# A change to a kernel

A Trainium2 kernel in Tile for eight cores. Each change is traced through the code before it is run; then its result is given, and at the end why.

## The inputs

From the reference program:

~~~python
kernel_name = 'mk_cond_resid_d4_seqx_r4_c06ce8'
~~~

The reference program's inputs, by name, type and shape, before any split over the cores:

~~~text
x: bfloat16 [32, 256, 256]
cond_1024: bfloat16 [32, 256]
L0_cond_W_z: bfloat16 [256, 256]
L0_cond_U_z: bfloat16 [256, 256]
L0_cond_C_z: bfloat16 [256, 256]
L0_cond_b_z: bfloat16 [256]
L0_cond_W_r: bfloat16 [256, 256]
L0_cond_U_r: bfloat16 [256, 256]
L0_cond_C_r: bfloat16 [256, 256]
L0_cond_b_r: bfloat16 [256]
L0_cond_W: bfloat16 [256, 256]
L0_cond_U: bfloat16 [256, 256]
L0_cond_C: bfloat16 [256, 256]
L0_cond_b: bfloat16 [256]
L1_cond_W: bfloat16 [256, 512]
L1_cond_b: bfloat16 [256]
L1_cond_alpha: bfloat16 [256]
L2_cond_W_f: bfloat16 [256, 256]
L2_cond_b_f: bfloat16 [256]
L2_cond_W_i: bfloat16 [256, 256]
L2_cond_b_i: bfloat16 [256]
L2_cond_W_h: bfloat16 [256, 256]
L2_cond_b_h: bfloat16 [256]
L3_cond_base_up: bfloat16 [256, 256]
L3_cond_base_down: bfloat16 [256, 256]
L3_cond_ln_gamma: bfloat16 [256]
L3_cond_ln_beta: bfloat16 [256]
L3_cond_W1: bfloat16 [256, 256]
L3_cond_bias1: bfloat16 [256]
L3_cond_W2: bfloat16 [256, 8192]
L3_cond_bias2: bfloat16 [8192]
~~~

## The kernel

This version passes the check below.

~~~python
from contextlib import ExitStack, nullcontext
from concourse import bass, mybir
from concourse.masks import make_identity
from concourse.replica_groups import CoreAddress, get_dma_mask_from_physical, logical_to_physical_core_id
AF = mybir.ActivationFunctionType
OP = mybir.AluOpType
BF = mybir.dt.bfloat16
F32 = mybir.dt.float32
NB, T, D = 4, 256, 256
EPS2 = 1e-8
RSQRT2 = 0.7071067811865476
NBT, NFT = 28, 12
NL1 = 4
def input_shard_spec():
    s = ("core_a", "core_b", "hbm")
    return {"x": (s, None, None), "L3_cond_W2": (None, s), "L3_cond_bias2": (s,)}
def kernel(tc, ins, outs):
    nc = tc.nc
    out = outs[0]
    V, S, G, PE = nc.vector, nc.scalar, nc.gpsimd, nc.tensor
    with tc.sbuf_pool(name="wp", bufs=1) as wp, tc.sbuf_pool(name="st", bufs=1) as st, tc.sbuf_pool(
        name="tp", bufs=2
    ) as tp, tc.psum_pool(name="pp", bufs=7) as pp, tc.psum_pool(name="pa", bufs=1) as pa:
        def ps(dt=F32):
            return pp.tile([128, 512 if dt is F32 else 1024], dt, name="ps", tag="ps")
        def ps2():
            return ps()[:].rearrange("p (b t) -> p b t", b=2)
        def tmp(name):
            return tp.tile([128, 2, T], BF, name=name, tag="b", bufs=NBT)
        def tmpf(name):
            return tp.tile([128, 2, T], F32, name=name, tag="f", bufs=NFT)
        acts = []
        def act(*a, **k):
            acts.append(S.activation(*a, **k))
        def act_copy(o, i):
            acts.append(S.copy(o, i))
        def loadw(name, eng, cols=D):
            t = wp.tile([128, 2, cols], BF, name="w_" + name)
            eng.dma_start(out=t[:], in_=ins[name].rearrange("(k p) c -> p k c", p=128))
            return t
        S.preload_act_table_set("sigmoid_and_others")
        warm = wp.tile([128, 512], BF, name="warm")
        V.memset(warm[:], 0.0)
        scratch = ps()
        for _ in range(12):
            PE.matmul(scratch[:], warm[:, 0:128], warm[:], start=True, stop=True)
        ident = wp.tile([128, 128], BF, name="ident")
        make_identity(nc, ident[:])
        rowsA = wp.tile([8, D], BF, name="rowsA")
        rowsB = wp.tile([128, D], BF, name="rowsB")
        G.memset(rowsB[:], 0.0)
        xin = wp.tile([128, NB, 2, D], BF, name="xin")
        def load_row(dst, i, name, eng):
            eng.dma_start(out=dst[i : i + 1, :], in_=ins[name].rearrange("(o d) -> o d", o=1))
        condall = wp.tile([32, D], BF, name="condall")
        for b in range(0, NB, 2):
            nc.sync.dma_start(out=xin[:, b : b + 2], in_=ins["x"][b : b + 2].rearrange("b (h p) d -> p b h d", p=128))
        pid = nc.sync.partition_id()
        nc.sync.dma_start(out=rowsA[0:4, :], in_=ins["cond_1024"][bass.ds(pid * NB, NB), :])
        Wz = loadw("L0_cond_W_z", nc.scalar)
        for i, n in enumerate(("L0_cond_b_z", "L0_cond_b_r", "L0_cond_b")):
            load_row(rowsA, 4 + i, n, nc.gpsimd)
        Wh = loadw("L0_cond_W", nc.scalar)
        Cz = loadw("L0_cond_C_z", nc.sync)
        Ch = loadw("L0_cond_C", nc.scalar)
        Wr = loadw("L0_cond_W_r", nc.sync)
        Cr = loadw("L0_cond_C_r", nc.scalar)
        Uz = loadw("L0_cond_U_z", nc.sync)
        Uh = loadw("L0_cond_U", nc.scalar)
        Ur = loadw("L0_cond_U_r", nc.sync)
        nc.gpsimd.dma_start(out=condall[:], in_=ins["cond_1024"][:, :])
        vecs = ["L1_cond_b", "L1_cond_alpha", "L2_cond_b_f", "L2_cond_b_i", "L2_cond_b_h", "L3_cond_ln_gamma",
                "L3_cond_ln_beta", "L3_cond_bias1"]
        for i, n in enumerate(vecs):
            load_row(rowsB, i, n, nc.sync)
        W1 = loadw("L3_cond_W1", nc.sync)
        L1W = loadw("L1_cond_W", nc.sync, 512)
        bias2 = wp.tile([128, 8], BF, name="bias2")
        nc.sync.dma_start(out=bias2[:], in_=ins["L3_cond_bias2"].rearrange("(m r) -> m r", r=8))
        W2 = loadw("L3_cond_W2", nc.sync, 1024)
        BD = loadw("L3_cond_base_down", nc.sync)
        BU = loadw("L3_cond_base_up", nc.sync)
        L2W = [loadw("L2_cond_" + n, nc.sync) for n in ("W_f", "W_i", "W_h")]
        vecT = wp.tile([128, 2, 16], F32, name="vecT")
        condT = wp.tile([128, 2, 4], BF, name="condT")
        BZ, BR, BH, B1, AL, BFG, BI, BHH, GA, BE, BB1 = 4, 5, 6, 8, 9, 10, 11, 12, 13, 14, 15
        def vec(i, e):
            return vecT[:, e, i : i + 1]
        def vectors(rows, n, at):
            p = ps(BF)
            for e in range(2):
                PE.transpose(p[:, e * 8 : e * 8 + n], rows[0:n, e * 128 : (e + 1) * 128], ident[0:n, 0:n])
            pv = p[:, 0:16].rearrange("p (e n) -> p e n", e=2)
            V.tensor_copy(vecT[:, :, at : at + n], pv[:, :, 0:n])
            if at == 0:
                V.tensor_copy(condT[:], pv[:, :, 0:4])
        xT = wp.tile([128, NB, 2, T], BF, name="xT")
        def xtrans(b):
            p = ps(BF)
            for e in range(2):
                for h in range(2):
                    PE.transpose(p[:, e * 256 + h * 128 : e * 256 + (h + 1) * 128], xin[:, b, h, e * 128 : (e + 1) * 128], ident[:])
            V.tensor_copy(xT[:, b], p[:, 0:512].rearrange("p (e t) -> p e t", e=2))
        v0 = wp.tile([128, 3, 2, 4], F32, name="v0")
        def cond0(m):
            C, bi = ((Cz, BZ), (Cr, BR), (Ch, BH))[m]
            pv = ps()
            for e in range(2):
                for k in range(2):
                    PE.matmul(pv[:, e * 4 : e * 4 + 4], C[:, k, e * 128 : (e + 1) * 128], condT[:, k], start=k == 0, stop=k == 1)
            for e in range(2):
                V.tensor_scalar(v0[:, m, e, :], pv[:, e * 4 : e * 4 + 4], vec(bi, e), None, op0=OP.add)
        xtrans(0)
        vectors(rowsA, 7, 0)
        cond0(0)
        cond0(2)
        xtrans(1)
        cond0(1)
        xtrans(2)
        xtrans(3)
        E2 = range(2)
        hbuf = [[st.tile([128, 2, 258], BF, name=f"h0_{b}_{i}") for i in range(2)] for b in range(NB)]
        for b in range(NB):
            for i in range(2):
                G.memset(hbuf[b][i][:, :, 0:1], 0.0)
        proj = [[None] * 3 for _ in range(NB)]
        rcur = [None] * NB
        hcur = [None] * NB
        flag = wp.tile([128, 2, NB], F32, name="flag")
        def sttile(name, b):
            return st.tile([128, 2, T], BF, name=f"{name}_{b}", tag=f"{name}_{b}")
        def one_minus(z):
            omz = tmpf("omz")
            G.tensor_scalar(omz[:], z[:], -1.0, 1.0, op0=OP.mult, op1=OP.add)
            return omz
        def scan_stage(z, hh, omz, hn):
            zhh = tmp("zhh")
            V.tensor_tensor(zhh[:], z[:], hh[:], op=OP.mult)
            for e in E2:
                V.tensor_tensor_scan(hn[:, e, 1:257], omz[:, e], zhh[:, e], 0.0, op0=OP.mult, op1=OP.add)
        def l0_first(b):
            got = {}
            for m, W, fn in ((0, Wz, AF.Sigmoid), (2, Wh, AF.Tanh), (1, Wr, AF.Sigmoid)):
                p = ps2()
                for e in E2:
                    for k in range(2):
                        PE.matmul(p[:, e], W[:, k, e * 128 : (e + 1) * 128], xT[:, b, k], start=k == 0, stop=k == 1)
                a = proj[b][m] = sttile(f"proj{m}", b)
                if m == 0:
                    dst = tmp("z")
                else:
                    dst = sttile("r" if m == 1 else "hh", b)
                got[m] = dst
                if m == 1:
                    for e in E2:
                        act(a[:, e], p[:, e], AF.Identity, bias=v0[:, m, e, b : b + 1])
                else:
                    V.tensor_tensor(a[:], p, v0[:, m, :, b : b + 1].to_broadcast([128, 2, T]), op=OP.add)
                act(dst[:], a[:], fn)
                if m == 0:
                    omz = one_minus(dst)
                if m == 2:
                    scan_stage(got[0], dst, omz, hbuf[b][0])
            rcur[b], hcur[b] = got[1], got[2]
            yield
        def gate_mm(b, m, U, rhs):
            p = ps2()
            PE.matmul(p, ident[:], proj[b][m][:], start=True, stop=False)
            for e in E2:
                for k in range(2):
                    PE.matmul(p[:, e], U[:, k, e * 128 : (e + 1) * 128], rhs[:, k, 0:T], start=False, stop=e == 1 and k == 1)
            return p
        def l0_iter(b, it, kind, last=False):
            hp = hbuf[b][(it + 1) % 2]
            hn = hbuf[b][it % 2]
            if kind == "F":
                act(rcur[b][:], gate_mm(b, 1, Ur, hp), AF.Sigmoid)
                yield
            rh, z = tmp("rh"), tmp("z")
            if kind != "Z":
                V.tensor_tensor(rh[:], rcur[b][:], hp[:, :, 0:T], op=OP.mult)
            act(z[:], gate_mm(b, 0, Uz, hp), AF.Sigmoid)
            omz = one_minus(z)
            yield
            if kind != "Z":
                act(hcur[b][:], gate_mm(b, 2, Uh, rh), AF.Tanh)
                yield
            scan_stage(z, hcur[b], omz, hn)
            yield
            if last:
                d = tmp("dif")
                G.tensor_tensor(d[:], hn[:, :, 1:257], hp[:, :, 1:257], op=OP.subtract)
                act(d[:], d[:], AF.Square, accum_out=flag[:, 0, b : b + 1])
        L1T = wp.tile([128, 4, D], BF, name="L1T")
        BUT = wp.tile([128, 2, D], BF, name="BUT")
        L2T = wp.tile([128, 3, 2, D], BF, name="L2T")
        leakd = wp.tile([128, 2, 128], mybir.dt.float16, name="leakd")
        leak = wp.tile([128, 2], F32, name="leak")
        lk = wp.tile([128, 2, 2], F32, name="lk")
        def wtrans(dst, src, cbs):
            p = ps(BF)
            for i, cb in enumerate(cbs):
                for o in range(2):
                    PE.transpose(p[:, i * 256 + o * 128 : i * 256 + (o + 1) * 128], src[:, o, cb * 128 : (cb + 1) * 128], ident[:])
            act_copy(dst, p[:, 0 : 256 * len(cbs)].rearrange("p (c o) -> p c o", o=256))
        def prep1():
            vectors(rowsB, 8, 8)
            wtrans(L1T[:], L1W, range(4))
            for e in range(2):
                V.tensor_scalar(leak[:, e : e + 1], vec(AL, e), -1.0, 1.0, op0=OP.mult, op1=OP.add)
                G.tensor_scalar(leakd[:, e], ident[:], leak[:, e : e + 1], None, op0=OP.mult)
                V.tensor_scalar(lk[:, e, 0:1], vec(AL, e), 0.0, 2.0, op0=OP.max, op1=OP.min)
                V.tensor_scalar(lk[:, e, 0:1], lk[:, e, 0:1], -1.0, 1.0, op0=OP.mult, op1=OP.add)
                V.tensor_scalar(lk[:, e, 1:2], lk[:, e, 0:1], -1.0, None, op0=OP.mult)
        def prep2():
            for m in range(3):
                wtrans(L2T[:, m], L2W[m], range(2))
            wtrans(BUT[:], BU, range(2))
        WD = st.tile([128, NB, 2, D], BF, name="WD")
        WU = st.tile([128, NB, 2, D], BF, name="WU")
        ad = {}
        def adapters_1():
            c4 = wp.tile([32, D], F32, name="c4")
            s4 = wp.tile([32, 8], F32, name="s4")
            rows2 = wp.tile([32, D], BF, name="rows2")
            V.tensor_reduce(s4[:, 0:1], condall[:], axis=mybir.AxisListType.X, op=OP.add)
            V.tensor_scalar(s4[:, 1:2], s4[:, 0:1], 1.0 / D, None, op0=OP.mult)
            V.tensor_scalar(c4[:], condall[:], s4[:, 1:2], None, op0=OP.subtract)
            sq = wp.tile([32, D], F32, name="sq")
            V.tensor_tensor(sq[:], c4[:], c4[:], op=OP.mult)
            V.tensor_reduce(s4[:, 2:3], sq[:], axis=mybir.AxisListType.X, op=OP.add)
            V.tensor_scalar(s4[:, 3:4], s4[:, 2:3], 1.0 / D, 1e-5, op0=OP.mult, op1=OP.add)
            G.memset(s4[:, 4:5], -0.5)
            G.tensor_tensor(s4[:, 5:6], s4[:, 3:4], s4[:, 4:5], op=OP.pow)
            V.tensor_scalar(rows2[:], c4[:], s4[:, 5:6], None, op0=OP.mult)
            p = ps(BF)
            for e in range(2):
                PE.transpose(p[:, e * 32 : e * 32 + 32], rows2[:, e * 128 : (e + 1) * 128], ident[0:32, 0:32])
            cT = wp.tile([128, 2, 32], BF, name="cT")
            for e in range(2):
                V.tensor_scalar(cT[:, e], p[:, e * 32 : e * 32 + 32], vec(GA, e), vec(BE, e), op0=OP.mult, op1=OP.add)
            p = ps()
            u = wp.tile([128, 2, 32], F32, name="u")
            er = wp.tile([128, 2, 32], F32, name="er")
            hT = wp.tile([128, 2, 32], BF, name="hT")
            for e in range(2):
                for k in range(2):
                    PE.matmul(p[:, e * 32 : e * 32 + 32], W1[:, k, e * 128 : (e + 1) * 128], cT[:, k], start=k == 0, stop=k == 1)
                V.tensor_scalar(u[:, e], p[:, e * 32 : e * 32 + 32], vec(BB1, e), None, op0=OP.add)
            act(er[:], u[:], AF.Erf, scale=RSQRT2)
            V.scalar_tensor_tensor(hT[:], er[:], 1.0, u[:], op0=OP.add, op1=OP.mult)
            ad["hT"] = hT
        wt = wp.tile([128, 8, 32], BF, name="wt")
        def adapters_2(cc):
            p = pa.tile([128, 512], F32, name="pa")
            W2v = W2[:].rearrange("p k (m r) -> p k m r", r=8)
            for r in range(8):
                for k in range(2):
                    PE.matmul(p[:, r * 32 : r * 32 + 32], W2v[:, k, :, r], ad["hT"][:, k], start=k == 0, stop=k == 1)
            snd = wp.tile([128, 8, 32], BF, name="snd")
            V.scalar_tensor_tensor(
                snd[:].rearrange("p s (b r) -> p r (s b)", r=8),
                p[:, 0:256].rearrange("p (r c) -> p r c", r=8),
                0.5,
                bias2[:].unsqueeze(2).to_broadcast([128, 8, 32]),
                op0=OP.mult,
                op1=OP.add,
            )
            cc.remote_dma_broadcast_einops(wt[:], snd[:], remote_sem=cc.sems[0], rearrange="R P S F -> S P R F")
            cc.wait_inc(cc.sems[0], 16, acquire=[wt[:]])
        def adapters_3():
            p = ps(BF)
            for g in range(8):
                PE.transpose(p[0:32, g * 128 : (g + 1) * 128], wt[:, g], ident[:])
            fac = wp.tile([32, 4, D], BF, name="fac")
            V.tensor_copy(fac[:], p[0:32, :].rearrange("p (q d) -> p q d", q=4))
            mask = wp.tile([32, NB], F32, name="mask")
            V.tensor_reduce(mask[:], ident[0:32, 0:32].rearrange("p (b r) -> p b r", r=8), axis=mybir.AxisListType.X, op=OP.add)
            ad["fac"], ad["mask"] = fac, mask
        def adapters_4(b):
            fac, mask = ad["fac"], ad["mask"]
            lm = tp.tile([32, 2, D], BF, name="lm")
            V.tensor_scalar(lm[:], fac[:, 1:3], mask[:, b : b + 1], None, op0=OP.mult)
            p = ps2()
            for e in range(2):
                PE.matmul(p[:, e], lm[:, 1, e * 128 : (e + 1) * 128], fac[:, 3], start=True, stop=True)
            V.tensor_tensor(WD[:, b], p, BD[:], op=OP.add)
            p = ps2()
            for e in range(2):
                PE.matmul(p[:, e], lm[:, 0, e * 128 : (e + 1) * 128], fac[:, 0], start=True, stop=True)
            V.tensor_tensor(WU[:, b], p, BUT[:], op=OP.add)
        x1 = [None] * NB
        x2 = [None] * NB
        pz1 = [None] * NB
        slope = [None] * NB
        last_step = [None] * NB
        hb1 = [[st.tile([128, 2, 258], BF, name=f"h1_{b}_{i}") for i in range(2)] for b in range(NB)]
        def add_bias(p, i, e):
            PE.matmul(p[:, e], rowsB[:, e * 128 : (e + 1) * 128], ident[:, i - 8 : i - 7].to_broadcast([128, T]), start=True, stop=False)
        def set_slope(b, y):
            sl = slope[b] = sttile("sl", b)
            act(sl[:], y, AF.Square)
            for e in E2:
                G.tensor_scalar(sl[:, e], sl[:, e], lk[:, e, 1:2], lk[:, e, 0:1], op0=OP.mult, op1=OP.add)
        def newton(b, i, gx, new_slope, last):
            hp = hb1[b][i % 2]
            hn = hb1[b][(i + 1) % 2]
            p = ps2()
            PE.matmul(p, ident[:], gx[:], start=True, stop=False)
            for e in E2:
                PE.matmul(p[:, e], leakd[:, e], hp[:, e, 1:257], start=False, stop=e == 1)
            y = tmp("y")
            act(y[:], p, AF.Tanh)
            yield
            if new_slope:
                set_slope(b, y[:])
            rho = tmp("rho")
            V.tensor_tensor(rho[:], y[:], hp[:, :, 2:258], op=OP.subtract)
            yield
            de = tmp("de")
            for e in E2:
                V.tensor_tensor_scan(de[:, e], slope[b][:, e], rho[:, e], 0.0, op0=OP.mult, op1=OP.add)
            V.tensor_tensor(hn[:, :, 2:258], hp[:, :, 2:258], de[:], op=OP.add)
            if last:
                last_step[b] = de
            yield
        def l1_first(b, h0):
            x1[b] = sttile("r", b)
            V.tensor_tensor(x1[b][:], xT[:, b], h0[:, :, 1:257], op=OP.add)
            for i in range(2):
                G.tensor_copy(hb1[b][i][:, :, 1], condT[:, :, b])
            p = ps2()
            for e in E2:
                add_bias(p, B1, e)
                for k in range(2):
                    PE.matmul(p[:, e], L1T[:, 2 + k, e * 128 : (e + 1) * 128], x1[b][:, k], start=False, stop=k == 1)
            yield
            pz1[b] = sttile("proj2", b)
            g = tmp("g")
            act(g[:], p, AF.Sigmoid)
            act_copy(pz1[b][:], p)
            yield
            gx = tmp("gx")
            V.tensor_tensor(gx[:], g[:], x1[b][:], op=OP.mult)
            act(hb1[b][0][:, :, 2:258], gx[:], AF.Tanh)
            yield
            yield from newton(b, 0, gx, True, False)
        def l1_iter(b, i, kind, last):
            hp = hb1[b][i % 2]
            if kind == "P":
                set_slope(b, hp[:, :, 2:258])
            p = ps2()
            PE.matmul(p, ident[:], pz1[b][:], start=True, stop=False)
            for e in E2:
                for k in range(2):
                    PE.matmul(p[:, e], L1T[:, k, e * 128 : (e + 1) * 128], hp[:, k, 1:257], start=False, stop=e == 1 and k == 1)
            g = tmp("g")
            act(g[:], p, AF.Sigmoid)
            yield
            gx = tmp("gx")
            V.tensor_tensor(gx[:], g[:], x1[b][:], op=OP.mult)
            yield
            yield from newton(b, i, gx, kind == "N", last)
        x3 = [None] * NB
        zer = wp.tile([128, T], BF, name="zer")
        V.memset(zer[:], 0.0)
        epsb = wp.tile([128, 1], F32, name="epsb")
        V.memset(epsb[:], EPS2)
        tri = wp.tile([128, T], BF, name="tri")
        G.memset(tri[:], 1.0)
        G.affine_select(out=tri[:], in_=tri[:], compare_op=OP.is_ge, fill=0.0, base=0, pattern=[[1, T]], channel_multiplier=-1)
        l2s = {}
        order = {}
        def l2_gates(b):
            h1 = hb1[b][NL1 % 2]
            x2[b] = sttile("proj0", b)
            V.tensor_tensor(x2[b][:], x1[b][:], h1[:, :, 2:258], op=OP.add)
            f, ig, sm = tmpf("fg"), tmpf("ig"), tmpf("sm")
            n = tmp("n")
            for m, dst, bi, fn in ((0, f, BFG, AF.Sigmoid), (1, ig, BI, AF.Sigmoid), (2, n, BHH, AF.Identity)):
                p = ps2()
                for e in E2:
                    add_bias(p, bi, e)
                    for k in range(2):
                        order["gates"] = PE.matmul(p[:, e], L2T[:, m, k, e * 128 : (e + 1) * 128], x2[b][:, k], start=False, stop=k == 1)
                with tc.issue_after(order["bar"].ins) if "bar" in order else nullcontext():
                    act(dst[:], p, fn)
                if m == 1:
                    G.tensor_tensor(sm[:], f[:], ig[:], op=OP.add)
            l2s[b] = (f, ig, n, sm)
        def l2_eps(b):
            f, ig, n, sm = l2s[b]
            t, fe = tmpf("t"), tmpf("fe")
            G.tensor_scalar(t[:], sm[:], EPS2, EPS2 * EPS2, op0=OP.mult, op1=OP.add)
            G.tensor_tensor(fe[:], f[:], t[:], op=OP.add)
            l2s[b] = (fe, ig, n, sm)
        def l2_ln(bs):
            with ExitStack() as stack:
                for i in acts[-24:]:
                    stack.enter_context(tc.issue_after(i.ins))
                pre = S.preload_act_table_set("natural_log_exp_and_others")
            with tc.issue_after(pre.ins):
                for b in bs:
                    ln = tmpf("ln")
                    act(ln[:], l2s[b][3][:], AF.Ln, bias=epsb[:])
                    l2_eps(b)
                    act(l2s[b][3][:], ln[:], AF.Exp, scale=-1.0)
            order["bar"] = acts[-1]
        def l2_scan(b):
            fn, ig, n, rc = l2s[b]
            V.tensor_tensor(fn[:], fn[:], rc[:], op=OP.mult)
            nw = tmp("nw")
            G.tensor_tensor(nw[:], ig[:], rc[:], op=OP.mult)
            V.tensor_tensor(nw[:], nw[:], n[:], op=OP.mult)
            sf, q = tmp("sf"), tmp("q")
            for e in E2:
                V.tensor_tensor_scan(sf[:, e, ::-1], fn[:, e, ::-1], zer[:], 1.0, op0=OP.mult, op1=OP.add)
            V.tensor_tensor(nw[:], nw[:], sf[:], op=OP.mult)
            p = ps(BF)
            for e in E2:
                for h in range(2):
                    PE.transpose(p[:, (e * 2 + h) * 128 : (e * 2 + h + 1) * 128], nw[:, e, h * 128 : (h + 1) * 128], ident[:])
            nwT = tp.tile([128, 2, 2, 128], BF, name="nwT", tag="b", bufs=NBT)
            act_copy(nwT[:], p[:, 0:512].rearrange("p (e h d) -> p e h d", e=2, h=2))
            yield
            for e in E2:
                V.tensor_tensor_scan(q[:, e], fn[:, e], zer[:], vec(b, e), op0=OP.mult, op1=OP.add)
            p = ps2()
            PE.matmul(p, ident[:], x2[b][:], start=True, stop=False)
            for e in E2:
                PE.matmul(p[:, e], nwT[:, e, 0], tri[:], start=False, stop=False)
                PE.matmul(p[:, e, 128:256], nwT[:, e, 1], tri[:, 0:128], start=False, stop=False)
            PE.matmul(p, ident[:], q[:], start=False, stop=True)
            x3[b] = sttile("proj1", b)
            act_copy(x3[b][:], p)
            yield
        yout = [st.tile([128, 2, D], BF, name=f"yout_{b}") for b in range(NB)]
        def l3(b):
            p = ps2()
            for e in E2:
                for k in range(2):
                    PE.matmul(p[:, e], WD[:, b, k, e * 128 : (e + 1) * 128], x3[b][:, k], start=k == 0, stop=k == 1)
            mid = tmp("mid")
            act(mid[:], p, AF.Gelu)
            yield
            p = ps2()
            for h in range(2):
                for k in range(2):
                    PE.matmul(p[:, h], mid[:, k, h::2], WU[:, b, k], start=k == 0, stop=False)
                for k in range(2):
                    PE.matmul(p[:, h, k * 128 : (k + 1) * 128], x3[b][:, k, h::2], ident[:], start=False, stop=k == 1)
            act_copy(yout[b][:], p)
            yield
        every = [wp.tile([128, 8, 2 * D], BF, name=f"every_{b}") for b in range(NB)]
        GROUPS = [list(range(8))]
        def gather(cc, bs):
            def store(r, b, src):
                nc.sync.dma_start(out=out[r * NB + b].rearrange("(p h) d -> p (h d)", h=2), in_=src)
            def mask_to_zero(arm, r):
                base = arm.logical - arm.logical % 8
                return get_dma_mask_from_physical(logical_to_physical_core_id(base + r), logical_to_physical_core_id(base))
            for arm in tc.SwitchCoreId([mybir.EngineType.Pool, mybir.EngineType.SP], n=128):
                me = arm.logical % 8
                if me:
                    dst = CoreAddress.from_physical(logical_to_physical_core_id(arm.logical - me))
                    for b in bs:
                        cc.remote_dma(
                            every[b][:, me],
                            yout[b][:].rearrange("p h d -> p (h d)"),
                            remote_sem=cc.sems[b],
                            pid=dst.pnc,
                            routing_id=dst.rid,
                            dma_engine_mask=mask_to_zero(arm, me),
                        )
                else:
                    if bs[0] == 0:
                        cc.wait_entry_barrier(synchronizes=[e[:] for e in every])
                    for b in bs:
                        store(0, b, yout[b][:].rearrange("p h d -> p (h d)"))
                        cc.wait_inc(cc.sems[b], sum(mask_to_zero(arm, r).bit_count() for r in range(1, 8)), acquire=[every[b][:]])
                        nc.sync.dma_start(
                            out=out.rearrange("(r b) (p h) d -> b p r (h d)", b=NB, h=2)[b][:, 1:8], in_=every[b][:, 1:8]
                        )
        def recurrent(b):
            yield from l0_first(b)
            for it, kind in enumerate("GFZF", 1):
                yield from l0_iter(b, it, kind, last=it == 4)
            yield from l1_first(b, hbuf[b][0])
            for i, kind in enumerate("NPC", 1):
                yield from l1_iter(b, i, kind, i == NL1 - 1)
            if b < 2:
                l2_gates(b)
                yield
        def lockstep(gens, offsets):
            live = list(zip(offsets, gens))
            tick = 0
            while live:
                live = [(o, c) for o, c in live if tick < o or next(c, "end") != "end"]
                tick += 1
                yield
        def tail(b):
            yield from l2_scan(b)
            yield from l3(b)
        def schedule():
            yield from lockstep([recurrent(b) for b in range(NB)], range(NB))
            for bs in ((0, 1), (2, 3)):
                for b in bs:
                    if b >= 2:
                        l2_gates(b)
                with tc.issue_after(order["bar"].ins) if "bar" in order else nullcontext():
                    l2_ln(bs)
            with tc.issue_after(order["gates"].ins):
                adapters_3()
                for b in range(NB):
                    adapters_4(b)
            yield
            yield from lockstep([tail(b) for b in range(NB)], range(NB))
            for b in range(NB):
                de = last_step[b]
                act(de[:], de[:], AF.Square, accum_out=flag[:, 1, b : b + 1])
            yield
        ticks = enumerate(schedule())
        def advance(upto):
            for tick in range(advance.at, upto):
                bar = order.get("bar")
                with tc.issue_after(bar.ins) if bar is not None else nullcontext():
                    if next(ticks, None) is None:
                        return
                    if tick in at:
                        at[tick]()
            advance.at = upto
        advance.at = 0
        at = {1: prep1, 2: adapters_1, 24: prep2}
        advance(4)
        with tc.collective(replica_groups=GROUPS, shared_outs=[wt[:]], sems=1) as cc:
            adapters_2(cc)
        advance(10)
        with tc.collective(replica_groups=GROUPS, shared_outs=[e[:] for e in every], sems=NB) as cc:
            advance(1000)
            gather(cc, range(NB))
~~~

## The check

Each version is built for the chip and then run in the instruction-level simulator with its race detector on. The run must end, and the outputs must be finite and agree with the reference within bounds. A version can fail by a data race, a semaphore race, a deadlock, NaN or inf, wrong values, a read of memory that it has not written, or a refusal by the build. The simulator fills memory that was never written with NaN and refuses most reads of bytes that still belong to an earlier tile. Tile gives a tile its slot at its first write; tiles of one tag take their slots in the order in which the code first writes them, while other ready work may be reordered; a deadlock over slots is found when the kernel is built. The race detector takes semaphore waits and drains, with what follows from them, as order. Queue order serves between TensorE's matmuls and transposes, except in the row-tile case below; on another engine it does not order a compute instruction's write after an earlier compute instruction's read, whatever the distance. It also counts as data races, when nothing orders them, two engines on one PSUM bank and 32-partition quadrant, reads included; two matmuls from different row tiles of one tiling mode into one bank and quadrant; and two Pool instructions in which different Q7 cores both read or both write the same 16 partitions, the cores being counted from each operand's start partition. A wait on an engine's compute instruction covers its earlier compute instructions. Most reads of SBUF or PSUM bytes last written under another tensor's name are refused, padding included.

## Change 1, to the kernel above

~~~diff
--- before.py
+++ after.py
@@ -8,6 +8,8 @@
 F32 = mybir.dt.float32
 NB, T, D = 4, 256, 256
 EPS2 = 1e-8
+LIMIT0, LIMIT1 = 512 * 2.0**-14, 512 * 2.0**-12
+SWEEPS = 256
 RSQRT2 = 0.7071067811865476
 NBT, NFT = 28, 12
 NL1 = 4
@@ -371,8 +373,7 @@
         G.affine_select(out=tri[:], in_=tri[:], compare_op=OP.is_ge, fill=0.0, base=0, pattern=[[1, T]], channel_multiplier=-1)
         l2s = {}
         order = {}
-        def l2_gates(b):
-            h1 = hb1[b][NL1 % 2]
+        def l2_gates(b, h1):
             x2[b] = sttile("proj0", b)
             V.tensor_tensor(x2[b][:], x1[b][:], h1[:, :, 2:258], op=OP.add)
             f, ig, sm = tmpf("fg"), tmpf("ig"), tmpf("sm")
@@ -481,6 +482,23 @@
                         nc.sync.dma_start(
                             out=out.rearrange("(r b) (p h) d -> b p r (h d)", b=NB, h=2)[b][:, 1:8], in_=every[b][:, 1:8]
                         )
+        fall = wp.tile([1, 8, 1], F32, name="fall")
+        again = wp.tile([1, 1], mybir.dt.int32, name="again")
+        def convergence(cc):
+            ok = wp.tile([128, 2, NB], BF, name="ok")
+            ones = wp.tile([128, 1], BF, name="ones")
+            mine = wp.tile([1, 1], F32, name="mine")
+            least = wp.tile([1, 1], F32, name="least")
+            G.memset(ones[:], 1.0)
+            for layer, limit in enumerate((LIMIT0, LIMIT1)):
+                V.tensor_scalar(ok[:, layer], flag[:, layer], limit, None, op0=OP.is_le)
+            p = ps()
+            PE.matmul(p[0:1, 0:8], ones[:], ok[:].rearrange("p l b -> p (l b)"), start=True, stop=True)
+            V.tensor_reduce(mine[:], p[0:1, 0:8], axis=mybir.AxisListType.X, op=OP.add)
+            cc.remote_dma_broadcast_einops(fall[:], mine[:], remote_sem=cc.sems[NB], repeat="R p f -> S p R f")
+            cc.wait_inc(cc.sems[NB], 16, acquire=[fall[:]])
+            V.tensor_reduce(least[:], fall[:], axis=mybir.AxisListType.XY, op=OP.min)
+            V.tensor_scalar(again[:], least[:], 128.0 * 2 * NB, None, op0=OP.is_lt)
         def recurrent(b):
             yield from l0_first(b)
             for it, kind in enumerate("GFZF", 1):
@@ -489,7 +507,7 @@
             for i, kind in enumerate("NPC", 1):
                 yield from l1_iter(b, i, kind, i == NL1 - 1)
             if b < 2:
-                l2_gates(b)
+                l2_gates(b, hb1[b][NL1 % 2])
                 yield
         def lockstep(gens, offsets):
             live = list(zip(offsets, gens))
@@ -506,7 +524,7 @@
             for bs in ((0, 1), (2, 3)):
                 for b in bs:
                     if b >= 2:
-                        l2_gates(b)
+                        l2_gates(b, hb1[b][NL1 % 2])
                 with tc.issue_after(order["bar"].ins) if "bar" in order else nullcontext():
                     l2_ln(bs)
             with tc.issue_after(order["gates"].ins):
@@ -535,6 +553,39 @@
         with tc.collective(replica_groups=GROUPS, shared_outs=[wt[:]], sems=1) as cc:
             adapters_2(cc)
         advance(10)
-        with tc.collective(replica_groups=GROUPS, shared_outs=[e[:] for e in every], sems=NB) as cc:
+        with tc.collective(replica_groups=GROUPS, shared_outs=[e[:] for e in every] + [fall[:]], sems=NB + 1) as cc:
             advance(1000)
+            convergence(cc)
             gather(cc, range(NB))
+        redo = nc.values_load(again[0:1, 0:1], min_val=0, max_val=1)
+        with tc.If(redo != 0):
+            order.clear()
+            for b in range(NB):
+                for _ in l0_first(b):
+                    pass
+            with tc.For_i(0, SWEEPS // 2):
+                for it in (1, 2):
+                    for _ in lockstep([l0_iter(b, it, "F") for b in range(NB)], range(NB)):
+                        pass
+            for _ in lockstep([l1_first(b, hbuf[b][0]) for b in range(NB)], range(NB)):
+                pass
+            with tc.For_i(0, SWEEPS // 2):
+                for i in (1, 2):
+                    for _ in lockstep([l1_iter(b, i, "N", False) for b in range(NB)], range(NB)):
+                        pass
+            acts.clear()
+            for bs in ((0, 1), (2, 3)):
+                for b in bs:
+                    l2_gates(b, hb1[b][1])
+                l2_ln(bs)
+                for _ in lockstep([tail(b) for b in bs], bs):
+                    pass
+            with tc.collective(replica_groups=GROUPS, shared_outs=[e[:] for e in every], sems=NB) as cc:
+                for b in range(NB):
+                    cc.remote_dma_broadcast_einops(
+                        every[b][:], yout[b][:].rearrange("p h d -> p (h d)"), remote_sem=cc.sems[b], repeat="R p f -> S p R f"
+                    )
+                for b in range(NB):
+                    cc.wait_inc(cc.sems[b], 16, acquire=[every[b][:]])
+            for b in range(NB):
+                nc.sync.dma_start(out=out.rearrange("(r b) (p h) d -> b p r (h d)", b=NB, h=2)[b], in_=every[b][:])
~~~

### Trace

1. Hunks in order.
 - Constants `LIMIT0`, `LIMIT1` (0.03125 and 0.125) and `SWEEPS` = 256.
 - `l2_gates(b)` becomes `l2_gates(b, h1)`; two call sites are edited.
 - `fall` [1,8,1] F32 and `again` [1,1] int32 in `wp`.
 - `convergence(cc)`: tiles `ok`, `ones`, `mine`, `least`, one `ps` bank, and semaphore `cc.sems[NB]`.
 - Second collective: `fall` joins `shared_outs`, `sems=NB + 1`, and `convergence` runs before `gather`.
 - After it: `nc.values_load`, and a `tc.If` holding two `For_i` loops, a second pass through every layer, a third collective and four stores.

2. Signature. The calls are `recurrent` for b < 2, `schedule` for b >= 2, and the redo block. All pass a second argument. In the main path it is `hb1[b][NL1 % 2]`, index 0, the buffer formerly chosen inside. Nothing changes there.

3. Is every column of `flag` written before `ok` reads it? Layer 0 comes from `accum_out=flag[:, 0, b : b + 1]` under `last`, true at it == 4 for each of four batches. Layer 1 comes from the loop at the end of `schedule`, `accum_out=flag[:, 1, b : b + 1]`, b = 0..3. `advance(1000)` runs the generator out before `convergence(cc)`. All eight columns are written under the name `flag`, and Tile sets the ACT to DVE semaphores.

4. Operands of the count. `ok[:, layer]` is [128,4] bf16 holding 0 or 1. The matmul has stationary `ones` [128,1] and moving `ok` [128,8], giving [1,8] in fp32 in one bank, with start and stop both set. `ones` is filled by `G.memset` in SBUF, legal for Pool. `V.tensor_reduce` has one PSUM input and an SBUF output. Each count is at most 128, the sum at most 1024, exact in fp32; `128.0 * 2 * NB` is 1024. `again` is 1 exactly when some core's count is short. The sense of the comparison is right.

5. PSUM. `p = ps()` takes one of the seven slots of tag "ps"; the last tail tiles free theirs by their `act_copy`. The bank has one TensorE writer and then one DVE reader, with a semaphore between. No second engine uses that live bank.

6. Broadcast. `mine[:]` is [p=1, f=1]; `repeat="R p f -> S p R f"` lands as [1,8,1], the shape of `fall`. The wait is `cc.wait_inc(cc.sems[NB], 16, acquire=[fall[:]])`, the count that `wt` uses for its eight-core broadcast. Could the small size change the increments? The Trainium skill's DMA page says a SWDGE transfer has all its engines post whatever the shape, and on HWDGE the sequencer fills the remainder; the helper's own split per peer is not printed. Nothing printed makes 16 depend on shape. `sems[4]` has no other user: `gather` uses `sems[0..3]`. So no foreign increment can meet this wait.

7. Does `fall` hold all eight values on read? The reduce with axis XY follows the wait with `acquire`, and each core writes its own R slot on all receivers. The result is one minimum, so `again` agrees on all cores, and no core can enter the third collective alone.

8. Entry barrier. Core 0's arm calls `cc.wait_entry_barrier(synchronizes=[e[:] for e in every])`, and now a broadcast in the same collective precedes it. Would a second wait on the barrier hang? The implementation of the barrier is not printed; whether it consumes its semaphore cannot be read here. Peers' sends into `every` come after their own broadcast in this collective, for which the readiness of all shared outs is announced. Nothing printed yields a hang; this stays the riskiest point.

9. Register. `values_load` reads `again[0:1, 0:1]`, int32, written by `V.tensor_scalar` into SBUF. Tile orders the load after it. Bounds 0 and 1 hold.

10. Redo, layer 0. `l0_first` rewrites `hbuf[b][0][:, :, 1:257]`; column 0 is still zero from the setup. Loop trip: it = 1 reads index 0 and writes index 1; it = 2 reads 1 and writes 0. First, middle and 128th trips are identical and end at index 0, matching `l1_first(b, hbuf[b][0])`. Tiles `rcur`, `hcur`, `proj` live outside the loop and are written before it. The tag `r_b` had `x1[b]` as its previous tile, last read by the main `l2_gates`, so its slot is free; `proj0_b`, `proj1_b` and `proj2_b` were last held by `x2`, `x3` and `pz1`, all read before the If.

11. Redo, layer 1. `newton(b, 0, ...)` leaves its result in `hb1[b][1]`. Loop: i = 1 reads index 1 and writes 0; i = 2 reads 0 and writes 1. The end is index 1, and `l2_gates(b, hb1[b][1])` reads that one. With kind "N", `set_slope` makes a fresh `sl` tile before the scan that reads it, so no slope tile is carried over a back edge. Slot count 1 suffices because the earlier `sl` is last read by the earlier scan.

12. Ordering edges. `order.clear()` precedes the block, so `l2_gates` in the first pair finds no bar; `acts.clear()` follows both loops, so `acts[-24:]` holds only the six gate activations of that block. For the second pair the bar and the acts are also inside the If. No edge reaches across a loop or back out, and all edges point from earlier code to later.

13. Slots in the redo. Tag "f" needs six tiles per batch at most (fg, ig, sm, ln, t, fe), 12 for a pair against `NFT` = 12. `lockstep(..., bs)` with offsets (2, 3) merely idles two ticks. The third collective's waits of 16 and its stores follow the same broadcast form; the store shapes are [128,8,512] on both sides.

14. Space. The added tiles have at most eight elements per partition; growth is a few hundred bytes with padding, small.

15. If the branch is taken, does the answer move? It solves the same fixed points with 256 sweeps, so values would approach the reference; whether the inputs meet the limits cannot be read from the code. The limits are mean squares of 2^-14 and 2^-12, loose for steps after several sweeps, so the branch is probably skipped.

16. Weighing. No printed line gives a fault: writers precede readers, buffer parities end where the next layer reads, and semaphores are separate. The riskiest new access is the read of `fall`, closed by `cc.wait_inc(cc.sems[NB], 16, acquire=[fall[:]])`. Remaining doubt is the repeated entry barrier and a collective inside an If, either of which would show as a hang or a refusal. The forecast is a pass.

Verdict before the run: it passes the check (chance of passing: 64 in 100).

### Result

The version passed the check.

## Why change 1 passed

A near version deadlocked:

~~~text
concourse.bass_interp.DeadlockException: Deadlock detected!
Tile ln_3312 (needed by I-3313, InstActivation from kernel.py::36) is waiting for a slot of tag 'f' of pool 'tp' (bufs=12); all of that tag's slots are held by fg_3189, fg_3220, fg_3251, fg_3282, ig_3190, ig_3221, ig_3252, ig_3283, sm_3191, sm_3222, sm_3253, sm_3284.
If the tiles on a line above must be live at the same time, raise bufs= for their tag or give some of them another tag.
Core 0, ins I-3316, InstTensorScalarPtr from kernel.py::395 deadlocked waiting for instruction I-3313, InstActivation from kernel.py::36 to start in instruction I-3316
[cut]
~~~

From that version to this one:

~~~diff
--- before.py
+++ after.py
@@ -575,9 +575,10 @@
                         pass
             acts.clear()
-            for b in range(NB):
-                l2_gates(b, hb1[b][1])
-            l2_ln(range(NB))
-            for _ in lockstep([tail(b) for b in range(NB)], range(NB)):
-                pass
+            for bs in ((0, 1), (2, 3)):
+                for b in bs:
+                    l2_gates(b, hb1[b][1])
+                l2_ln(bs)
+                for _ in lockstep([tail(b) for b in bs], bs):
+                    pass
             with tc.collective(replica_groups=GROUPS, shared_outs=[e[:] for e in every], sems=NB) as cc:
                 for b in range(NB):
~~~

The place most likely to break is tag "f" of pool "tp", `NFT` = 12, inside the redo. `l2_gates` first-writes three such tiles per batch (fg, ig, sm); `l2_ln` first-writes three more (ln, t, fe). Gates for all four batches hold 4 × 3 = 12. `sm` and `ig` are last read in `l2_scan`, which needs the Exp's result, and the Exp needs `ln`; `fg` waits for `l2_eps`, whose tiles follow `ln` in code order. A thirteenth tile has no slot. The message says so: `ln_3312` waits while four fg, four ig and four sm hold all slots. I-3316, at line 395, is the `t` write in `l2_eps`.

`for bs in ((0, 1), (2, 3)):` prevents it. One pair's gates hold 6, and ln, t, fe twice bring the total to 12 even with no release. Then `lockstep([tail(b) for b in bs], bs)` reads the pair's last `ig`, `rc` and `fe`, and tail takes no "f" tile, so the next pair finds slots.

The main path also reaches 12 before batch 2's `ln`: six left by batches 0 and 1, six from gates 2 and 3. There `l2_ln((0, 1))` has already run, so ready `l2_scan` work can release slots; in the near version's redo no batch was past its Ln. The slot rules come from the check's statement and the message.

On a chip. No chip run of this version is shown, and a pass in the simulator leaves that open.

The trace in hindsight. The forecast was right. Step 13 decided it: six "f" tiles per batch, 12 for a pair, against 12. It stopped there, not saying that `tail` of the first pair must release slots for the second, nor how the main path manages; step 16 named `fall` as the riskiest access instead. Steps 6 and 8 rested on unprinted helpers. For step 6 the settled rule is that each sender of a `repeat=` push into an SBUF tile such as `fall` adds 2, so eight give 16. The pass settles step 8's doubt and the collective inside an If as far as the build and this run go. Whether the run took the redo branch is not shown, so its values remain not run as far as the evidence goes.

To carry over. When a stage is repeated for more batches in a Tile kernel, count the tiles of one tag that are live at the first write of the next one, and check that some ready reader can release a slot without needing that write.
